# A change to a kernel

A Trainium2 kernel in raw Bass. Each change is traced through the code before it is run; then its result is given, and at the end why.

## The inputs

The reference program's inputs, by name, type and shape:

~~~text
L0_attn_x: float32 [2, 4096, 512]
L0_attn_wq: float32 [512, 512]
L0_attn_wk: float32 [512, 512]
L0_attn_wv: float32 [512, 512]
L0_attn_wo: float32 [512, 512]
L0_attn_wg1: float32 [512, 128]
L0_attn_wg2: float32 [128, 512]
L0_attn_norm_w: float32 [512]
L0_ffn_W_r: float32 [512, 512]
L0_ffn_W_k: float32 [512, 512]
L0_ffn_W_v: float32 [512, 512]
L0_ffn_mu_r: float32 [512]
L0_ffn_mu_k: float32 [512]
L0_c: float32 [2, 512]
L0_wmod: float32 [512, 3072]
~~~

## The kernel

This version passes the check below. Parts that the changes do not touch are left out, as marked.

~~~python
import concourse.bass as bass
from concourse import mybir
from contextlib import ExitStack
F32 = mybir.dt.float32
F32R = mybir.dt.float32r
I32 = mybir.dt.int32
ALU = mybir.AluOpType
ACT = mybir.ActivationFunctionType
P = 128
B, T, E = 2, 4096, 512
H = 4
KT = E // P
TB = 256
NC = TB // P
NB = B * T // TB
# ... lines 16 to 27 left out
def adaln_kernel(nc, x, wq, wk, wv, wo, wg1, wg2, norm_w, W_r, W_k, W_v, mu_r, mu_k, c, wmod, out):
# ... lines 29 to 32 left out
    def at(name, shape, kb, dt=F32):
        return nc.alloc_sbuf_tensor_at(name, shape, dt, offset=base + int(kb * 1024))
    def sem(ctx, name):
        return ctx.enter_context(nc.semaphore(name))
# ... lines 37 to 39 left out
    with ExitStack() as top:
        bank = [top.enter_context(nc.psum_tensor(f"bank{n}", [P, 512], F32)) for n in range(6)]
        lvl2 = top.enter_context(nc.psum_tensor("lvl2", [P, 1024], F32))
# ... lines 43 to 49 left out
        mhalf = at("mhalf", [P, NC], 1.25)
# ... lines 51 to 61 left out
        for name, kt, n, kb in (("q", KT, E, 30), ("k", KT, E, 46), ("v", KT, E, 62), ("o", KT, E, 78),
                                ("g1", KT, P, 94), ("g2", 1, E, 98)):
# ... lines 64 to 74 left out
    for ch in range(NC):
# ... lines 76 to 79 left out
    for ch in range(NC):
# ... lines 81 to 84 left out
def ln_rstd(pool, ln, mhalf, n):
    pool.wait_ge(ln["ve_ready"], n + 1)
    pool.tensor_tensor(out=ln["rs"][:, :], in0=ln["ve"][:, :], in1=mhalf[:, :], op=ALU.pow).then_inc(ln["rstd"], 1)
def ln_apply(dve, ln, n):
    dve.wait_ge(ln["rstd"], n + 1)
    for ch in range(NC):
# ... lines 91 to 93 left out
def fresh(n):
    return n % BPB == 0
# ... lines 96 to 105 left out
def blocks(nc, at, sem, wait, env):
    bank, lbank, ident, mhalf, masks, ident32 = (
        env[n] for n in ("bank", "lbank", "ident", "mhalf", "masks", "ident32"))
    W, gab, scl, sft, xf, x2d, of = (env[n] for n in ("W", "gab", "scl", "sft", "xf", "x2d", "of"))
    ln, xs, xn = (env[n] for n in ("ln", "xs", "xn"))
    mur, muk = (env["vec"][:, (B + n) * KT:(B + n + 1) * KT] for n in (1, 2))
    cT, nw = env["vec"][:, 0:B * KT], env["vec"][:, B * KT:(B + 1) * KT]
    lvl2, wmod, ones = (env[n] for n in ("lvl2", "wmod", "ones"))
    LAST = NB - 1
    SA, CA, GA, SB, CB, GB = range(6)
    MODS = (CA, SA, GA, GB, CB, SB)
    with ExitStack() as ctx:
        mod_raw = {v: at(f"mod_raw{v}", [P, KT, E], kb) for v, kb in ((CA, 78), (SA, 86), (GA, 178), (GB, 186), (CB, 78), (SB, 86))}
        w_raw = {"q": at("raw_q", [P, KT, E], 170), "k": at("raw_k", [P, KT, E], 18), "v": at("raw_v", [P, KT, E], 160),
# ... lines 120 to 132 stand in the diff
        mod_in = [sem(ctx, f"mod_in{n}") for n in range(6)]
        w_in, w_hi, w_lo = ({name: sem(ctx, f"w{name}_{what}") for name in w_raw} for what in ("in", "hi_set", "lo_set"))
        mod_cols, mod_set, gates_sb, mag, sgn, floor, gates_set, diag_set, gates_spread, gab_set = (
            sem(ctx, n) for n in ("mod_cols", "mod_set", "gates_sb", "mag", "sgn", "floor", "gates_set", "diag_set", "gates_spread", "gab_set"))
# ... lines 137 to 139 left out
        hT = [at(f"hT_{part}", [P, KT, TB], 106 + 4 * i, F32R) for i, part in enumerate(("hi", "lo"))]
# ... lines 141 to 146 left out
        V = [at(f"V{n}", [P, NC, E], 142 + 4 * n) for n in range(2)]
        og = [at(f"og{n}", [P, NC, E], 150 + 4 * n) for n in range(2)]
        g1 = [at(f"g1_{part}", [P, TB], 158 + i, F32R) for i, part in enumerate(("hi", "lo"))]
# ... lines 150 to 152 left out
        T = {2: Tot[:, 0:512], 8: TS[:, 0:128], 32: TS[:, 256:288], 64: TS[:, 288:304], 128: TS[:, 304:312]}
# ... lines 154 to 171 left out
        rl = at("rl", [P, KT, TB], 138)
# ... lines 173 to 177 left out
        mm = {n: sem(ctx, f"mm_{n}") for n in ("t1", "q", "k", "v", "g1", "gate", "lvl", "kt", "o", "ds", "t2", "wo",
                                               "fk", "fr", "fv")}
        h_full, q_sig, k_f, v_sb, g1_hi, gate_sb, kt_sb, ogt_hi, merged_act, qf_sb = (
            sem(ctx, n) for n in ("h_full", "q_sig", "k_f", "v_sb", "g1_hi", "gate_sb", "kt_sb", "ogt_hi", "merged_act", "qf_sb"))
        h_hi, q_sb, qodd, f_eq, f_sb, level, merged, g1_lo, ogt_lo, s_mid, s_new, og_sb, sto_s, varo, ve_o, y_sb = (
            sem(ctx, n) for n in ("h_hi", "q_sb", "qodd", "f_eq", "f_sb", "level", "merged", "g1_lo", "ogt_lo",
# ... lines 184 to 189 left out
        relu, ka_hi, h_sb, r_sig, xk_hi, xr_hi = (sem(ctx, n) for n in ("relu", "ka_hi", "h_sb", "r_sig", "xk_hi_s", "xr_hi_s"))
        halo, diff, xk_f, xr_f, xk_lo, xr_lo, sq, ka_lo, rv = (
            sem(ctx, n) for n in ("halo", "diff", "xk_f", "xr_f", "xk_lo_s", "xr_lo_s", "sq", "ka_lo_s", "rv"))
# ... lines 193 to 201 left out
        with nc.Block() as block:
            @block.sync
            def _(sp):
# ... lines 205 to 216 left out
                def rows_in(dst, src, done):
                    sp.dma_start(dst[:, :, :], src.rearrange("(k p) n -> p k n", p=P)).then_inc(done, 16)
                def mod_load(v):
                    rows_in(mod_raw[v], wmod[:, v * E:(v + 1) * E], mod_in[v])
                sp.dma_start(vrows[0:B * KT, :], env["c"].rearrange("b (k p) -> (b k) p", p=P)).then_inc(small_in, 16)
# ... lines 222 to 238 stand in the diff
                for n in range(2 * NB - 1):
                    if n == 0:
                        sp.wait_ge(w_lo["k"], 2)
# ... lines 242 to 245 left out
                    if n == LAST - 1:
                        sp.wait_ge(fw_lo["k"], KT)
                        sp.dma_start(raw["v"][:, :, :], env["W_v"].rearrange("(k p) n -> p k n", p=P)).then_inc(raw_in["v"], 16)
# ... lines 249 to 255 left out
            def _(pool):
                def rstd_o(n):
                    pool.wait_ge(ve_o, n + 1)
                    pool.tensor_tensor(out=rso[:, :], in0=veo[:, :], in1=mhalf[:, :], op=ALU.pow).then_inc(rstdo, 1)
# ... lines 260 to 263 left out
                def gate_b(m, ch):
                    pool.wait_ge(r_sig, 2 * m + ch + 1)
                    if m == 0:
                        pool.wait_ge(gab_set, 4)
                    pool.tensor_tensor(out=r[:, ch, :], in0=r[:, ch, :], in1=gab[:, m // BPB + B, :], op=ALU.mult).then_inc(r_gb, 1)
# ... lines 269 to 300 left out
                pool.memset(ident[:, :], 0.0).then_inc(step_pool, 1)
                pool.memset(mhalf[:, :], -0.5).then_inc(step_pool, 1)
                pool.memset(mean_m[:, :], 1.0 / E).then_inc(step_pool, 1)
                pool.memset(ones[:, :], 1.0).then_inc(step_pool, 1)
                pool.memset(maskf[:, :, :], 1.0).then_inc(step_pool, 1)
                pool.wait_ge(step_pool, 5)
# ... lines 307 to 310 left out
                pool.tensor_tensor(out=nwm[:, :, :], in0=mean_m[:, :].unsqueeze(1).to_broadcast([P, KT, P]),
                                   in1=nw.unsqueeze(2).to_broadcast([P, KT, P]), op=ALU.mult).then_inc(nwm_set, 1)
                for n, m in enumerate(LEVELS[:5]):
                    nb = 64 // m
                    view = maskf[:, n, :].rearrange("p (n m) -> p n m", m=m)
                    pool.affine_select(out=view, in_=view, compare_op=ALU.is_ge, fill=0.0, base=0,
                                       pattern=[[-2 * m, nb], [0, m]], channel_multiplier=1).then_inc(step_pool, 1)
                    pool.wait_ge(step_pool, 6 + 2 * n)
                    pool.affine_select(out=view, in_=view, compare_op=ALU.is_ge, fill=0.0, base=m - 1,
                                       pattern=[[2 * m, nb], [0, m]], channel_multiplier=-1).then_inc(step_pool, 1)
# ... lines 321 to 327 left out
            def _(act):
                def h_affine(n):
                    act.wait_ge(h_lo, n) if n > 0 else None
                    for k in range(KT):
                        if k % 2 == 0:
                            act.wait_ge(mm["t1"], 2 * n + k // 2 + 1)
                        src = bank[5 - 5 * (k // 2)][:, (k % 2) * TB:(k % 2 + 1) * TB]
                        act.activation(hF[:, k, :], src, ACT.Identity, scale=scl[0][:, n // BPB, k:k + 1],
                                       bias=sft[0][:, n // BPB, k:k + 1]).then_inc(h_full, 1)
                def h2_affine(m, banks):
                    act.wait_ge(halo, m + 1)
                    for k in range(KT):
                        if k % 2 == 0:
                            act.wait_ge(mm["t1"], 2 * (NB + m) + k // 2 + 1)
# ... lines 342 to 344 left out
                def q_gate(n, par, pair):
                    act.wait_ge(mm["q"], 2 * n + pair + 1)
                    act.activation(Q[par][:, 4 * pair:4 * pair + 4, :, :],
                                   bank[2 + pair][:, :].rearrange("p (g b t) -> p g b t", b=QB, t=32),
                                   ACT.Sigmoid).then_inc(q_sig, 1)
                def k_and_f(n, par, pair):
                    act.wait_ge(mm["k"], 2 * n + pair + 1)
                    act.activation(K[par][:, 4 * pair:4 * pair + 4, :].rearrange("p g t -> p (g t)"), bank[4 + pair][:, :], ACT.Sigmoid)
                    act.activation(f[:, 4 * pair:4 * pair + 4, :].rearrange("p g t -> p (g t)"), bank[4 + pair][:, :],
                                   ACT.Sigmoid, scale=-1.0).then_inc(k_f, 1)
                def v_copy(n, par, ch):
                    act.wait_ge(mm["v"], 2 * n + ch + 1)
                    act.copy(V[par][:, ch, :], bank[ch][:, :]).then_inc(v_sb, 1)
                def g1_high(n):
                    act.wait_ge(mm["g1"], n + 1)
                    act.copy(g1[0][:, :], bank[2][:, 0:TB]).then_inc(g1_hi, 1)
                def gate(n, par, ch):
                    wait(act, sto_s, 2 * (n - 1))
                    act.wait_ge(mm["gate"], 2 * n + ch + 1)
                    act.activation(og[par][:, ch, :], bank[ch][:, :], ACT.Sigmoid).then_inc(gate_sb, 1)
# ... lines 365 to 367 left out
                def spread_diagonal(n):
                    act.wait_ge(merged, NM * (n + 1))
                    wait(act, mm["o"], 2 * n)
                    for b in range(QB):
                        quad = slice(32 * b, 32 * b + 32)
                        last = act.copy(A[quad, :, quad], A32[quad, :, :])
                    last.then_inc(merged_act, 1)
                def merge_32(n, par):
                    act.wait_ge(mm["lvl"], NL * n + 4)
                    src = level_bank(4, par)[:, 0:G * 16].rearrange("p (g t) -> p g t", t=32)
                    for q in range(2):
                        for o in range(2):
                            tile = slice(64 * q + 32 * o, 64 * q + 32 * o + 32)
                            last = act.copy(A[64 * q:64 * q + 32, o::2, 64 * q + 32:64 * q + 64], src[tile, :, :])
                    last.then_inc(merged_act, 1)
# ... lines 383 to 394 left out
                def weight_high(name):
                    act.wait_ge(raw_in[name], 16)
                    act.wait_ge(mm[{"k": "q", "r": "k", "v": "v"}[name]], 2 * NB)
                    act.copy(F[name][0][:, :, :], raw[name][:, :, :]).then_inc(fw_hi[name], 1)
                def high(m, name):
                    ready, used, part, full, done = ((xk_f, "fk", xk, xk32, xk_hi) if name == "k" else
# ... lines 401 to 405 left out
                    act.copy(part[0][:, :, :], full[:, :, :]).then_inc(done, 1)
                def relu_of(m, pair):
                    act.wait_ge(mm["fk"], 2 * m + pair + 1)
# ... lines 409 to 418 stand in the diff
                    if m == 0:
                        act.wait_ge(fw_lo["v"], KT)
                    act.copy(ka[0][:, 2 * pair:2 * pair + 2, :], rl[:, 2 * pair:2 * pair + 2, :]).then_inc(ka_hi, 1)
                def r_sigmoid(m, ch):
                    act.wait_ge(mm["fr"], 2 * m + ch + 1)
                    wait(act, x3, 2 * m)
                    act.activation(r[:, ch, :], RR[ch][:, :], ACT.Sigmoid).then_inc(r_sig, 1)
                def gate_copy(n, src):
                    act.wait_ge(gates_spread, n + 1)
                    act.copy(gab[:, n, :], src[:, :]).then_inc(gab_set, 1)
                def attention_body(n):
# ... lines 430 to 432 left out
                            ogt_high(n - 1, ch)
                    if n == 0:
# ... lines 435 to 453 stand in the diff
                    q_final(n, par)
# ... lines 455 to 461 stand in the diff
                        gate(n + 1, 1 - par, ch)
# ... lines 463 to 470 stand in the diff
                def crossing():
                    n, par = LAST, LAST % 2
                    ogt_high(n - 1, 0)
                    ogt_high(n - 1, 1)
                    high(0, "k")
# ... lines 476 to 485 stand in the diff
                    merge_64(n, par)
# ... lines 487 to 491 left out
                    high(1, "k")
# ... lines 493 to 501 stand in the diff
                def ffn_body(m):
# ... lines 503 to 509 stand in the diff
                        h2_affine(m + 1, TT)
# ... lines 511 to 515 left out
                def split_high(name, part, of):
                    act.wait_ge(w_in[name], 16)
                    dst, src = W[name][0], w_raw[name]
                    if of == 2:
                        cols = slice(part * E // 2, (part + 1) * E // 2)
                        act.copy(dst[:, :, cols], src[:, :, cols]).then_inc(w_hi[name], 1)
                    else:
# ... lines 523 to 530 stand in the diff
                h_affine(0)
                split_high("q", 0, 2)
# ... lines 533 to 538 left out
                split_high("g1", 0, 1)
                split_high("g2", 0, 1)
                for pair in range(2):
                    k_and_f(0, 0, pair)
# ... lines 543 to 553 stand in the diff
                crossing()
                for m in range(1, NB):
                    ffn_body(m)
            @block.vector
            def _(dve):
                def h_high(n):
                    dve.wait_ge(h_full, 4 * (n + 1))
# ... lines 561 to 564 left out
                def q_silu(n, par, pair):
                    dve.wait_ge(q_sig, 2 * n + pair + 1)
                    dst = Q[par][:, 4 * pair:4 * pair + 4, :, :]
                    dve.scalar_tensor_tensor(out=dst, in0=bank[2 + pair][:, :].rearrange("p (g b t) -> p g b t", b=QB, t=32),
                                             scalar=QSCALE, in1=dst,
                                             op0=ALU.mult, op1=ALU.mult).then_inc(q_sb, 1)
                def f_signed(n, par, pair, eq):
                    dve.wait_ge(k_f, 2 * n + pair + 1)
                    dst = f[:, 4 * pair:4 * pair + 4, :].rearrange("p g t -> p (g t)")
                    wait(dve, f_sb, 2 * n + pair)
                    dve.tensor_scalar(eq, dst, 0.5, 2.0, ALU.is_equal, ALU.mult).then_inc(f_eq, 1)
                    dve.wait_ge(f_eq, 2 * n + pair + 1)
                    dve.scalar_tensor_tensor(out=dst, in0=eq, scalar=-1.0, in1=dst,
                                             op0=ALU.add, op1=ALU.mult).then_inc(f_sb, 1)
                def q_odd(n, par):
                    dve.wait_ge(f_sb, 2 * (n + 1))
                    dve.wait_ge(q_sb, 2 * (n + 1))
                    dve.tensor_tensor(out=Qo[par], in0=Q[par][:, :, :, 1::2],
                                      in1=f[:, :, :].rearrange("p g (b t) -> p g b t", b=QB)[:, :, :, 1::2],
                                      op=ALU.mult).then_inc(qodd, 1)
                def g1_low(n):
                    dve.wait_ge(g1_hi, n + 1)
                    dve.tensor_tensor(out=g1[1][:, :], in0=bank[2][:, 0:TB], in1=g1[0][:, :].bitcast(F32),
                                      op=ALU.subtract).then_inc(g1_lo, 1)
                def ogt_low(n, ch):
                    dve.wait_ge(ogt_hi, 2 * n + ch + 1)
                    dve.tensor_tensor(out=ogT[1][:, ch, :, :].rearrange("p k t -> p (k t)"), in0=bank[ch][:, :],
                                      in1=ogT[0][:, ch, :, :].rearrange("p k t -> p (k t)").bitcast(F32),
                                      op=ALU.subtract).then_inc(ogt_lo, 1)
# ... lines 594 to 600 stand in the diff
                                             in1=gab[:, n // BPB, :],
                                             op0=ALU.mult, op1=ALU.mult).then_inc(y_sb, 1)
                def first_update(n, par):
# ... lines 604 to 609 left out
                    dve.tensor_tensor(out=T[2].rearrange("p (g n) -> p g n", g=G), in0=fe, in1=f[:, :, 1::2], op=ALU.mult
                                      ).then_inc(tabs, 1)
                    dve.tensor_tensor(out=tq[:, :, :, :, 1], in0=Qo[par], in1=fq, op=ALU.mult)
                    dve.tensor_tensor(out=tq[:, :, :, :, 0], in0=tq[:, :, :, :, 0], in1=fq, op=ALU.mult)
                    dve.tensor_tensor(out=tk, in0=tk, in1=f[:, :, 1::2], op=ALU.mult).then_inc(level, 1)
# ... lines 615 to 620 left out
                def neighbours(n, i):
# ... lines 622 to 624 left out
                    dve.tensor_tensor(out=d[:, :, 0:3], in0=t[:, :, 0:3], in1=t[:, :, 1:4], op=ALU.mult).then_inc(tabs, 1)
# ... lines 626 to 634 left out
                def joint(n, i):
# ... lines 636 to 638 left out
                    dve.tensor_tensor(out=d[:, :, 3], in0=d[:, :, 0], in1=t[:, :, 2], op=ALU.mult).then_inc(tabs, 1)
                    dve.tensor_tensor(out=t[:, :, 1], in0=d[:, :, 1], in1=t[:, :, 3], op=ALU.mult).then_inc(tabs, 1)
                    dve.tensor_tensor(out=T[4 * m], in0=d[:, :, 0], in1=d[:, :, 2], op=ALU.mult).then_inc(tabs, 1)
# ... lines 642 to 679 left out
                def level_update(n, par, m, idx):
# ... lines 681 to 698 left out
                    dve.tensor_tensor(out=k, in0=k, in1=t[:, :, 1:2].to_broadcast([P, nb, m]), op=ALU.mult).then_inc(level, 1)
# ... lines 700 to 703 left out
                def diagonal(n, par):
                    dve.wait_ge(mm["lvl"], NL * n + 1)
                    wait(dve, merged_act, 3 * (n - 1) + 1)
                    dve.tensor_tensor(out=A32[:, :, :], in0=near_diagonal(par),
                                      in1=ident32[:, :].unsqueeze(1).to_broadcast([P, G, 32]), op=ALU.mult).then_inc(merged, 1)
# ... lines 709 to 715 left out
                def gated(n, ch):
                    dve.wait_ge(mm["o"], 2 * n + ch + 1)
                    dve.wait_ge(gate_sb, 2 * n + ch + 1)
                    dst = og[n % 2][:, ch, :]
                    dve.tensor_tensor(out=dst, in0=bank[2][:, :], in1=dst, op=ALU.mult).then_inc(og_sb, 1)
# ... lines 721 to 743 left out
                def shift(m, name):
                    if name == "k":
                        dve.wait_ge(h_sb, m + 1)
                        if m == 0:
                            dve.wait_ge(mm["lvl"], NL * LAST)
                            dve.wait_ge(qf_sb, LAST)
                        dve.tensor_tensor(out=dd[:, :, :], in0=h2[:, :, 1:TB + 1], in1=h2[:, :, 0:TB], op=ALU.subtract).then_inc(diff, 1)
                        dve.wait_ge(diff, m + 1)
                        if m == 0:
                            dve.wait_ge(mm["kt"], kept_before(LAST))
                    elif m == 0:
                        dve.wait_ge(mm["o"], 2 * LAST)
                        dve.wait_ge(mm["ds"], kept_before(LAST))
                    dst, mu, s = (xk32, muk, xk_f) if name == "k" else (xr32, mur, xr_f)
                    for k in range(KT):
                        last = dve.scalar_tensor_tensor(out=dst[:, k, :], in0=dd[:, k, :], scalar=mu[:, k:k + 1],
                                                        in1=h2[:, k, 0:TB], op0=ALU.mult, op1=ALU.add)
# ... lines 761 to 767 left out
                def low(m, name):
                    part, full, hi_s, lo_s = (xk, xk32, xk_hi, xk_lo) if name == "k" else (xr, xr32, xr_hi, xr_lo)
                    dve.wait_ge(hi_s, m + 1)
                    dve.tensor_tensor(out=part[1][:, :, :], in0=full[:, :, :], in1=part[0][:, :, :].bitcast(F32),
                                      op=ALU.subtract).then_inc(lo_s, 1)
                def weight_low(name, quarters):
                    hi, lo = F[name]
                    dve.wait_ge(fw_hi[name], 1)
# ... lines 776 to 781 stand in the diff
                                      in1=ka[0][:, 2 * pair:2 * pair + 2, :].bitcast(F32), op=ALU.subtract).then_inc(ka_lo, 1)
                def gated_v(m, ch):
                    dve.wait_ge(mm["fv"], 2 * m + ch + 1)
                    dve.wait_ge(r_gb, 2 * m + ch + 1)
                    dve.tensor_tensor(out=r[:, ch, :], in0=FV[ch][:, :], in1=r[:, ch, :], op=ALU.mult).then_inc(rv, 1)
                def apply_next(n):
                    dve.wait_ge(mm["t1"], 2 * n)
                    ln_apply(dve, ln, n)
                def mod_columns(n, dst, src, place, added):
                    dve.wait_ge(mod_cols, n + 1)
                    view = src[:, place * KT * B:(place + 1) * KT * B].rearrange("p (t b) -> p b t", b=B)
                    dve.tensor_scalar(dst[:, :, :], view, added, None, ALU.add).then_inc(mod_set, 1)
                def second_mods():
                    dve.wait_ge(mod_cols, 6)
                    dve.tensor_scalar(scl[1][:, :, :], bank[1][:, 16:24].rearrange("p (t b) -> p b t", b=B), 1.0, None, ALU.add)
                    dve.tensor_copy(sft[1][:, :, :], bank[1][:, 24:32].rearrange("p (t b) -> p b t", b=B))
                    for v in range(2):
                        last = dve.tensor_copy(graw[:, v * B * KT:(v + 1) * B * KT].rearrange("p (b t) -> p b t", b=B),
                                               bank[1][:, 8 * v:8 * v + 8].rearrange("p (t b) -> p b t", b=B))
                    last.then_inc(gates_sb, 1)
                    dve.wait_ge(gates_sb, 1)
                    dve.scalar_tensor_tensor(out=gmag[:, :], in0=graw[:, :], scalar=-1.0, in1=graw[:, :],
                                             op0=ALU.mult, op1=ALU.max).then_inc(mag, 1)
                    dve.tensor_scalar(gsgn[:, :], graw[:, :], 0.0, 2.0, ALU.is_ge, ALU.mult).then_inc(sgn, 1)
                    dve.wait_ge(mag, 1)
                    dve.tensor_scalar(gmag[:, :], gmag[:, :], FLOOR, None, ALU.max).then_inc(floor, 1)
                    dve.wait_ge(sgn, 1)
# ... lines 809 to 815 stand in the diff
                                                        in1=mean_sb[:, :], op0=ALU.mult, op1=ALU.subtract)
                    last.then_inc(wo_centred, 1)
                def spread_ready(v):
                    dve.wait_ge(gates_set, 1)
                    dve.tensor_tensor(out=diag[v][:, :, :], in0=ident[:, :].unsqueeze(1).to_broadcast([P, B * KT, P]),
                                      in1=gmag[:, v * B * KT:(v + 1) * B * KT].unsqueeze(2).to_broadcast([P, B * KT, P]),
                                      op=ALU.mult).then_inc(diag_set, 1)
                def split_low_o(quarters):
                    dve.wait_ge(w_hi["o"], 1)
                    for k in quarters:
                        dve.tensor_tensor(out=W["o"][1][:, k, :], in0=w_raw["o"][:, k, :], in1=W["o"][0][:, k, :].bitcast(F32),
                                          op=ALU.subtract).then_inc(w_lo["o"], 1)
                def attention_body(n):
# ... lines 829 to 835 left out
                    if n > 0:
                        gated_var(n - 1)
# ... lines 838 to 844 stand in the diff
                    pair_merge(n, par, 0)
                    q_silu(n + 1, 1 - par, 0)
                    joint(n, 1)
                    q_silu(n + 1, 1 - par, 1)
# ... lines 849 to 857 stand in the diff
                        weight_low("k", [0])
                    level_update(n, par, 32, 4)
                    f_signed(n + 1, 1 - par, 1, xn[:, 0, :])
                    if n == LAST - 1:
                        weight_low("k", [1])
                    ln_stats(dve, ln, n + 2)
                    level_update(n, par, 64, 5)
                    q_odd(n + 1, 1 - par)
                    ln_var(dve, ln, n + 2)
                    apply_next(n + 2)
                    g1_low(n + 1)
# ... lines 869 to 876 stand in the diff
                        weight_low("r", [0])
                    gated(n, 0)
# ... lines 879 to 884 left out
                    if n == LAST - 1:
# ... lines 886 to 890 left out
                    if n == LAST - 1:
# ... lines 892 to 894 left out
                def crossing():
                    n, par = LAST, LAST % 2
# ... lines 897 to 918 left out
                    level_update(n, par, 32, 4)
                    weight_low("v", [0])
# ... lines 921 to 926 stand in the diff
                    ka_low(0, 0)
                    ka_low(0, 1)
# ... lines 929 to 938 left out
                    ogt_low(n, 0)
                    ln_stats(dve, ln, n + 3)
# ... lines 941 to 946 stand in the diff
                    wo_scale(n, 0, bank[2])
                    wo_scale(n, 1, bank[3])
# ... lines 949 to 954 stand in the diff
                            ln_stats(dve, ln, n + 2)
                    if m + 1 < NB:
# ... lines 957 to 969 left out
                def split_low(name, part, of):
                    dve.wait_ge(w_hi[name], part + 1)
                    hi, lo = W[name]
                    cols = slice(part * E // 2, (part + 1) * E // 2) if of == 2 else slice(0, E)
                    dve.tensor_tensor(out=lo[:, :, cols], in0=w_raw[name][:, :, cols], in1=hi[:, :, cols].bitcast(F32),
                                      op=ALU.subtract).then_inc(w_lo[name], 1)
                dve.wait_ge(vec_turned, 1)
                dve.tensor_copy(env["vec"][:, :], bank[5][:, 0:(B + 3) * KT]).then_inc(vec_sb, 1)
                dve.wait_ge(sig_ready, 1)
                dve.tensor_tensor(out=csil[:, :, :].rearrange("p b k -> p (b k)"), in0=cT, in1=csig[:, :],
                                  op=ALU.mult).then_inc(silu_ready, 1)
# ... lines 981 to 993 left out
                dve.wait_ge(w_hi["g1"], 1)
                dve.tensor_tensor(out=W["g1"][1][:, :, :], in0=w_raw["g1"][:, :, :], in1=W["g1"][0][:, :, :].bitcast(F32),
                                  op=ALU.subtract).then_inc(w_lo["g1"], 1)
# ... lines 997 to 1002 left out
                dve.wait_ge(mm["t1"], 2)
                ln_apply(dve, ln, 1)
                g1_low(0)
                dve.wait_ge(mod_cols, 2)
                dve.memset(A[:, :, :], 0.0)
                dve.wait_ge(step_pool, 5 + 2 * 5)
# ... lines 1009 to 1026 left out
            def _(pe):
# ... lines 1028 to 1032 left out
                def turn_xn(n, banks):
                    pe.wait_ge(ln["xn_ready"], n + 1)
                    for k in range(KT):
# ... lines 1036 to 1038 left out
                        if k % 2:
                            last.then_inc(mm["t1"], 1)
                def t1(n):
                    turn_xn(n, (bank[5], bank[0]))
# ... lines 1043 to 1053 left out
                def gate_rows(ch):
                    product(bank[ch][:, :], lambda a, s: g1[a][:, ch * P:(ch + 1) * P],
                            lambda b, s: W["g2"][b][:, s, :], 1).then_inc(mm["gate"], 1)
# ... lines 1057 to 1061 left out
                def wo_rows(n, ch, dst):
                    pe.wait_ge(ogt_lo, 2 * n + ch + 1)
                    product(dst[:, :], lambda a, s: ogT[a][:, ch, s, :],
                            lambda b, s: W["o"][b][:, s, :], KT).then_inc(mm["wo"], 1)
                def spread_gates(v, b, dst):
                    pe.wait_ge(diag_set, v + 1)
                    pe.matmul(dst[:, :], ones[:, :], diag[v][:, b * KT:(b + 1) * KT, :], start=True, stop=True).then_inc(gates_spread, 1)
                def near_scores(n, par):
# ... lines 1070 to 1072 left out
                    pe.wait_ge(k_f, 2 * (n + 1))
# ... lines 1074 to 1118 left out
                def output(n, par, ch):
                    from_state = ch > 0 or not fresh(n)
# ... lines 1121 to 1144 left out
                def attention_body(n):
                    par = n % 2
# ... lines 1147 to 1155 stand in the diff
                        wait(pe, y_sb, 2 * (n - 1))
                        t2(n - 1, 1 - par, 1)
# ... lines 1158 to 1161 left out
                        pe.wait_ge(mean_copied, 1)
                    pair_product(n, par, 0)
# ... lines 1164 to 1192 stand in the diff
                    g1_rows()
                    if n > 0:
                        pe.wait_ge(s_mid, n)
                        if n == 1:
                            pe.wait_ge(w_lo["o"], KT)
# ... lines 1198 to 1204 stand in the diff
                        turn_keys(n, par, ch)
                    pe.wait_ge(g1_lo, n + 2)
                    for ch in range(NC):
                        pe.wait_ge(v_sb, 2 * (n + 1) + ch + 1)
                        gate_rows(ch)
                    pe.wait_ge(merged_act, 3 * (n + 1))
                    pe.wait_ge(qf_sb, n + 1)
                    if not fresh(n):
                        pe.wait_ge(s_new, state_news(n - 1))
                    pe.wait_ge(v_sb, 2 * (n + 1))
                    pe.wait_ge(g1_lo, n + 2)
                    output(n, par, 0)
# ... lines 1217 to 1223 stand in the diff
                    pe.wait_ge(gate_sb, 2 * (n + 1) + 1)
                    t1(n + 2)
                    if n > 0:
                        pe.wait_ge(gate_sb, 2 * (n + 2))
# ... lines 1228 to 1234 stand in the diff
                def crossing():
                    n, par = LAST, LAST % 2
# ... lines 1237 to 1262 left out
                    pe.wait_ge(relu, 1)
# ... lines 1264 to 1286 left out
                    pe.wait_ge(relu, 2)
# ... lines 1288 to 1292 left out
                def ffn_body(m):
                    if m > 1:
                        pe.wait_ge(xk_lo, m + 1)
                        for d in range(KT):
                            if d % 2 == 0:
                                pe.wait_ge(relu, 2 * (m - 1) + d // 2 + 1)
# ... lines 1299 to 1303 left out
                    for ch in range(NC):
                        pe.wait_ge(r_sig, 2 * (m - 1) + ch + 1)
                        if m == 1:
                            pe.wait_ge(y_sb, 2 * LAST + ch + 1)
# ... lines 1308 to 1312 left out
                def mod_product(n, dst):
                    v = MODS[n]
                    pe.wait_ge(mod_in[v], 16)
                    place = n if n < 2 else n - 2
                    for t in range(KT):
                        col = (place * KT + t) * B
                        for k in range(KT):
                            for b in range(QB):
                                quad = slice(32 * b, 32 * b + 32)
                                last = pe.matmul(dst[quad, col:col + B], mod_raw[v][:, k, t * P + 32 * b:t * P + 32 * b + 32],
                                                 csil[:, :, k], start=(k == 0), stop=(k == KT - 1))
                    last.then_inc(mod_cols, 1)
                pe.wait_ge(const_set, 1)
                pe.wait_ge(small_in, 64)
                count = (B + 3) * KT
                pe.transpose(bank[5][:, 0:count], vrows[:, :], ident[0:count, 0:count]).then_inc(vec_turned, 1)
                pe.wait_ge(silu_ready, 1)
                mod_product(0, lbank[0])
                mod_product(1, lbank[1])
                t1(0)
                pe.wait_ge(h_lo, 1)
                for pair in range(2):
                    pe.wait_ge(w_lo["q"], pair + 1)
                    rows_of("q", pair, 2, "q")
                pe.wait_ge(h_full, 4)
                for pair in range(2):
                    pe.wait_ge(w_lo["k"], pair + 1)
                    rows_of("k", pair, 4, "k")
                pe.wait_ge(w_lo["v"], 1)
                for ch in range(NC):
                    v_rows(ch)
# ... lines 1344 to 1364 stand in the diff
                for m in range(1, NB):
                    ffn_body(m)
# ... lines 1367 to 1369 left out
def kernel(**inputs):
# ... lines 1371 to 1381 left out
    args.append(nc.dram_tensor("out_0", (B, T, E), _mybir.dt.float32, kind="ExternalOutput").ap())
# ... lines 1383 to 1385 left out
~~~

## The check

Each version is built for the chip and then run in the instruction-level simulator with its race detector on. The run must end, and the outputs must be finite and agree with the reference within bounds. A version can fail by a data race, a semaphore race, a deadlock, NaN or inf, wrong values, a read of memory that it has not written, or a refusal by the build. The simulator fills memory that was never written with NaN and refuses most reads of bytes that still belong to an earlier tile.

## Change 1, to the kernel above

~~~diff
--- before.py
+++ after.py
@@ -120,13 +120,12 @@
                  "o": at("raw_o", [P, KT, E], 194), "g1": at("raw_g1", [P, KT, P], 202), "g2": at("raw_g2", [P, 1, E], 204)}
         vrows = at("vrows", [(B + 3) * KT, P], 134)
         csig = at("csig", [P, B * KT], 134.5)
-        csil = at("csil", [P, B, KT], 1.46875)
+        csil = at("csil", [P, B, KT], 134.625)
         mean_m = at("mean_m", [P, P], 135)
         maskf = at("maskf", [P, 5, 64], 136)
         mean_sb = at("mean_sb", [P, E], 146)
         nwm = at("nwm", [P, KT, P], 148)
-        diag = [at(f"diag{n}", [P, B * KT, P], kb) for n, kb in enumerate((178, 202))]
-        warm = at("warm", [P, 1], 207.4375)
+        diag = [at(f"diag{n}", [P, B * KT, P], kb) for n, kb in enumerate((154, 186))]
         graw, gmag, gsgn = (at(name, [P, 2 * B * KT], 207.21875 + n / 16) for n, name in enumerate(("graw", "gmag", "gsgn")))
         small_in, vec_turned, vec_sb, sig_ready, silu_ready, const_set, step_pool = (
             sem(ctx, n) for n in ("small_in", "vec_turned", "vec_sb", "sig_ready", "silu_ready", "const_set", "step_pool"))
@@ -222,17 +221,11 @@
                 sp.dma_start(vrows[(B + 1) * KT:(B + 2) * KT, :], env["mu_r"].rearrange("(k p) -> k p", p=P)).then_inc(small_in, 16)
                 ln_load(sp, ln, xf, 0)
                 mod_load(CA)
-                mod_load(SA)
-                rows_in(w_raw["q"], env["wq"], w_in["q"])
                 rows_in(w_raw["k"], env["wk"], w_in["k"])
                 sp.wait_ge(mod_cols, 1)
                 rows_in(w_raw["v"], env["wv"], w_in["v"])
-                rows_in(w_raw["g1"], env["wg1"], w_in["g1"])
-                rows_in(w_raw["g2"], env["wg2"], w_in["g2"])
                 ln_load(sp, ln, xf, 1)
-                rows_in(w_raw["o"], env["wo"], w_in["o"])
                 mod_load(GA)
-                mod_load(GB)
                 mod_load(CB)
                 sp.wait_ge(mod_cols, 2)
                 mod_load(SB)
@@ -409,10 +402,6 @@
                     wait(act, ka_lo, 2 * m)
                     act.activation(rl[:, 2 * pair:2 * pair + 2, :].rearrange("p k t -> p (k t)"), KK[pair][:, :],
                                    ACT.Relu).then_inc(relu, 1)
-                def square(m, pair):
-                    part = rl[:, 2 * pair:2 * pair + 2, :].rearrange("p k t -> p (k t)")
-                    act.wait_ge(relu, 2 * m + pair + 1)
-                    act.activation(part, part, ACT.Square).then_inc(sq, 1)
                 def ka_high(m, pair):
                     act.wait_ge(sq, 2 * m + pair + 1)
                     wait(act, mm["fv"], 2 * m)
@@ -435,19 +424,20 @@
                         act.wait_ge(w_lo["v"], 1)
                     for pair in range(2):
                         q_gate(n + 1, 1 - par, pair)
+                    if n == 0:
+                        gate_copy(0, bank[0])
+                        gate_copy(1, bank[1])
                     k_and_f(n + 1, 1 - par, 0)
-                    if n == LAST - 1:
-                        weight_high("k")
-                    k_and_f(n + 1, 1 - par, 1)
-                    if n in (1, 2):
-                        gate_copy(n + 1, bank[1])
-                    v_copy(n + 1, 1 - par, 0)
-                    spread_diagonal(n)
-                    merge_32(n, par)
                     if n == 0:
                         act.wait_ge(wo_centred, 1)
                         act.wait_ge(mod_cols, 6)
                         act.copy(W["o"][0][:, :, :], w_raw["o"][:, :, :]).then_inc(w_hi["o"], 1)
+                    if n == LAST - 1:
+                        weight_high("k")
+                    k_and_f(n + 1, 1 - par, 1)
+                    v_copy(n + 1, 1 - par, 0)
+                    spread_diagonal(n)
+                    merge_32(n, par)
                     if n == LAST - 1:
                         weight_high("r")
                     v_copy(n + 1, 1 - par, 1)
@@ -455,7 +445,7 @@
                     merge_64(n, par)
                     g1_high(n + 1)
                     if n == 0:
-                        gate_copy(0, bank[3])
+                        gate_copy(2, bank[3])
                     for ch in range(chunks_kept(n)):
                         keys_turned(n, ch)
                     for ch in range(NC):
@@ -463,8 +453,8 @@
                     if n + 2 < NB:
                         h_affine(n + 2)
                     if n == 0:
-                        gate_copy(1, bank[1])
-                    if n == 2:
+                        gate_copy(3, bank[1])
+                        act.wait_ge(w_lo["o"], KT)
                         for name in "kr":
                             act.dma_start(raw[name][:, :, :], env["W_" + name].rearrange("(k p) n -> p k n", p=P)
                                           ).then_inc(raw_in[name], 16)
@@ -476,10 +466,8 @@
                     weight_high("v")
                     high(0, "r")
                     relu_of(0, 0)
-                    square(0, 0)
                     spread_diagonal(n)
                     relu_of(0, 1)
-                    square(0, 1)
                     merge_32(n, par)
                     q_final(n, par)
                     r_sigmoid(0, 0)
@@ -493,9 +481,7 @@
                     ogt_high(n, 0)
                     high(1, "r")
                     relu_of(1, 0)
-                    square(1, 0)
                     relu_of(1, 1)
-                    square(1, 1)
                     ogt_high(n, 1)
                     ka_high(1, 0)
                     ka_high(1, 1)
@@ -503,7 +489,6 @@
                     if m > 1:
                         for pair in range(2):
                             relu_of(m, pair)
-                            square(m, pair)
                         for pair in range(2):
                             ka_high(m, pair)
                     if m + 1 < NB:
@@ -523,8 +508,10 @@
                         act.copy(dst[:, :, :], src[:, :, :]).then_inc(w_hi[name], 1)
                 act.dma_start(vrows[B * KT:(B + 1) * KT, :], env["norm_w"].rearrange("(k p) -> k p", p=P)).then_inc(small_in, 16)
                 act.dma_start(vrows[(B + 2) * KT:(B + 3) * KT, :], env["mu_k"].rearrange("(k p) -> k p", p=P)).then_inc(small_in, 16)
-                act.wait_ge(step_pool, 2)
-                act.activation(warm[:, :], mhalf[:, 0:1], ACT.Sigmoid)
+                act.dma_start(mod_raw[SA][:, :, :], wmod[:, SA * E:(SA + 1) * E].rearrange("(k p) n -> p k n", p=P)).then_inc(mod_in[SA], 16)
+                for name in ("q", "g1", "g2", "o"):
+                    act.dma_start(w_raw[name][:, :, :], env["w" + name].rearrange("(k p) n -> p k n", p=P)).then_inc(w_in[name], 16)
+                act.dma_start(mod_raw[GB][:, :, :], wmod[:, GB * E:(GB + 1) * E].rearrange("(k p) n -> p k n", p=P)).then_inc(mod_in[GB], 16)
                 act.wait_ge(vec_sb, 1)
                 act.activation(csig[:, :], cT, ACT.Sigmoid).then_inc(sig_ready, 1)
                 act.wait_ge(mod_set, 2)
@@ -543,11 +530,11 @@
                 for ch in range(NC):
                     v_copy(0, 0, ch)
                 g1_high(0)
-                h_affine(1)
                 for ch in range(NC):
                     gate(0, 0, ch)
                 act.wait_ge(mean_ready, 1)
                 act.copy(mean_sb[:, :], lbank[0][:, :]).then_inc(mean_copied, 1)
+                h_affine(1)
                 for n in range(LAST):
                     attention_body(n)
                 h2_affine(0, (bank[5], bank[0]))
@@ -594,7 +581,7 @@
                 def wo_scale(n, ch, src):
                     dve.wait_ge(mm["wo"], 2 * n + ch + 1)
                     dve.wait_ge(rstdo, n + 1)
-                    if n == 0:
+                    if n == 0 or fresh(n):
                         dve.wait_ge(gab_set, 2)
                     wait(dve, x2_sb, 2 * (n - 1) + ch + 1)
                     dve.scalar_tensor_tensor(out=y[:, ch, :], in0=src[:, :], scalar=rso[:, ch:ch + 1],
@@ -776,6 +763,10 @@
                     for k in quarters:
                         dve.tensor_tensor(out=lo[:, k, :], in0=raw[name][:, k, :], in1=hi[:, k, :].bitcast(F32),
                                           op=ALU.subtract).then_inc(fw_lo[name], 1)
+                def square(m, pair):
+                    part = rl[:, 2 * pair:2 * pair + 2, :]
+                    dve.wait_ge(relu, 2 * m + pair + 1)
+                    dve.tensor_tensor(out=part, in0=part, in1=part, op=ALU.mult).then_inc(sq, 1)
                 def ka_low(m, pair):
                     dve.wait_ge(ka_hi, 2 * m + pair + 1)
                     dve.tensor_tensor(out=ka[1][:, 2 * pair:2 * pair + 2, :], in0=rl[:, 2 * pair:2 * pair + 2, :],
@@ -809,7 +800,6 @@
                     dve.wait_ge(floor, 1)
                     dve.scalar_tensor_tensor(out=gmag[:, :], in0=gsgn[:, :], scalar=-1.0, in1=gmag[:, :],
                                              op0=ALU.add, op1=ALU.mult).then_inc(gates_set, 1)
-                def centre_wo():
                     dve.wait_ge(mean_copied, 1)
                     for k in range(KT):
                         last = dve.scalar_tensor_tensor(out=w_raw["o"][:, k, :], in0=w_raw["o"][:, k, :], scalar=nw[:, k:k + 1],
@@ -838,7 +828,8 @@
                         ogt_low(n - 1, 0)
                         ogt_low(n - 1, 1)
                     else:
-                        centre_wo()
+                        second_mods()
+                        spread_ready(0)
                     neighbours(n, 1)
                     pair_update(n, par, 0)
                     variants(n, par, 1)
@@ -849,9 +840,7 @@
                     pair_update(n, par, 1)
                     pair_merge(n, par, 1)
                     if n == 0:
-                        dve.wait_ge(mod_cols, 6)
-                        second_mods()
-                        spread_ready(0)
+                        spread_ready(1)
                     dve.wait_ge(mm["t1"], 2 * (n + 2))
                     f_signed(n + 1, 1 - par, 0, xn[:, 0, :])
                     if n == LAST - 1:
@@ -869,8 +858,7 @@
                     if n == LAST - 1:
                         weight_low("k", [2, 3])
                     if n == 0:
-                        split_low_o(range(KT))
-                        spread_ready(1)
+                        split_low_o([1, 2, 3])
                     if n > 0:
                         wo_scale(n - 1, 0, bank[3])
                     if n == LAST - 1:
@@ -921,6 +909,8 @@
                     ln_stats(dve, ln, n + 2)
                     level_update(n, par, 64, 5)
                     ln_var(dve, ln, n + 2)
+                    square(0, 0)
+                    square(0, 1)
                     weight_low("v", [1, 2, 3])
                     apply_next(n + 2)
                     gated(n, 0)
@@ -941,6 +931,8 @@
                     ln_var(dve, ln, n + 3)
                     low(1, "r")
                     apply_next(n + 3)
+                    square(1, 0)
+                    square(1, 1)
                     ogt_low(n, 1)
                     ka_low(1, 0)
                     ka_low(1, 1)
@@ -949,6 +941,8 @@
                 def ffn_body(m):
                     n = NB + m
                     if m > 1:
+                        for pair in range(2):
+                            square(m, pair)
                         for pair in range(2):
                             ka_low(m, pair)
                         if m + 2 < NB:
@@ -1147,9 +1141,10 @@
                     near_scores(n, par)
                     if n == 0:
                         pe.wait_ge(gate_sb, 2)
-                        mod_product(2, bank[1])
+                        for i in range(2, 6):
+                            mod_product(i, bank[1])
                     if n == 1:
-                        pe.wait_ge(gab_set, 2)
+                        pe.wait_ge(gab_set, 4)
                     if n > 0:
                         pe.wait_ge(h_full, 4 * (n + 2))
                         t2(n - 1, 1 - par, 0)
@@ -1164,29 +1159,22 @@
                     wait(pe, s_mid, n)
                     rows_of("q", 1, 2, "q")
                     if n == 0:
-                        mod_product(3, bank[1])
+                        pe.wait_ge(h_full, 8)
+                        spread_gates(0, 0, bank[0])
+                        spread_gates(0, 1, bank[1])
                     if n > 0:
                         pe.wait_ge(s_new, state_news(n - 1))
                         pe.wait_ge(kt_sb, kept_before(n))
                     rows_of("k", 0, 4, "k")
-                    if n == 0:
-                        mod_product(4, bank[1])
                     pair_product(n, par, 1)
                     pe.wait_ge(h_full, 4 * (n + 2))
                     rows_of("k", 1, 4, "k")
-                    if n == 0:
-                        mod_product(5, bank[1])
-                    if n in (1, 2):
-                        pe.wait_ge(ogt_lo, 2 * n)
-                        spread_gates(1, n - 1, bank[1])
                     pe.wait_ge(gate_sb, 2 * (n + 1))
                     wait(pe, ogt_lo, 2 * n)
+                    if n == 0:
+                        pe.wait_ge(gab_set, 2)
                     v_rows(0)
                     level_product(n, par, 4)
-                    if n == 0:
-                        pe.wait_ge(diag_set, 1)
-                    if n in (1, 2):
-                        pe.wait_ge(gab_set, n + 2)
                     v_rows(1)
                     level_product(n, par, 5)
                     pe.wait_ge(q_sb, 2 * (n + 2))
@@ -1198,7 +1186,7 @@
                         wo_rows(n - 1, 0, bank[3])
                     else:
                         pe.wait_ge(q_sb, 2 * (n + 2))
-                        spread_gates(0, 0, bank[3])
+                        spread_gates(1, 0, bank[3])
                     pe.wait_ge(level, NU * (n + 1))
                     pe.wait_ge(k_f, 2 * (n + 2))
                     for ch in range(chunks_kept(n)):
@@ -1217,7 +1205,7 @@
                     if n > 0:
                         pe.wait_ge(y_sb, 2 * (n - 1) + 1)
                     else:
-                        pe.wait_ge(gab_set, 1)
+                        pe.wait_ge(gab_set, 3)
                     for ch in range(chunks_kept(n)):
                         state_step(n, par, ch)
                     pe.wait_ge(kt_sb, kept(n, chunks_kept(n) - 1))
@@ -1228,7 +1216,7 @@
                         wo_rows(n - 1, 1, bank[1])
                     else:
                         pe.wait_ge(gate_sb, 2 * (n + 2))
-                        spread_gates(0, 1, bank[1])
+                        spread_gates(1, 1, bank[1])
                     pe.wait_ge(s_mid, n + 1)
                     pe.wait_ge(og_sb, 2 * n + 1)
                     output(n, par, 1)
@@ -1344,21 +1332,20 @@
                 pe.wait_ge(q_sb, 1)
                 pe.wait_ge(w_lo["g1"], 1)
                 g1_rows()
-                pe.wait_ge(k_f, 2)
-                pe.wait_ge(v_sb, 1)
-                t1(1)
+                pe.wait_ge(g1_lo, 1)
+                pe.wait_ge(w_lo["g2"], 1)
+                pe.wait_ge(v_sb, 2)
+                for ch in range(NC):
+                    gate_rows(ch)
                 pe.wait_ge(mod_set, 2)
                 pe.wait_ge(nwm_set, 1)
                 pe.wait_ge(w_in["o"], 16)
                 for k in range(KT):
                     last = pe.matmul(lbank[0][:, :], nwm[:, k, :], w_raw["o"][:, k, :], start=(k == 0), stop=(k == KT - 1))
                 last.then_inc(mean_ready, 1)
-                pe.wait_ge(g1_lo, 1)
-                pe.wait_ge(w_lo["g2"], 1)
-                pe.wait_ge(v_sb, 2)
-                pe.wait_ge(h_full, 8)
-                for ch in range(NC):
-                    gate_rows(ch)
+                pe.wait_ge(k_f, 2)
+                pe.wait_ge(gate_sb, 1)
+                t1(1)
                 for n in range(LAST):
                     attention_body(n)
                 crossing()
~~~

### Trace

1. The hunks, in the diff's order.
 - Buffers: `csil` moves from 1.46875 to 134.625 KiB. `diag` moves from 178/202 to 154/186. `warm` goes.
 - SP: the loads of SA, q, g1, g2, o and GB leave this queue.
 - ACT helpers: `square` goes; `rl` and `sq` are affected.
 - ACT body: `gate_copy(0)` and `gate_copy(1)` come early from banks 0 and 1. The `W["o"][0]` copy comes before the second `k_and_f`. `gate_copy(2)` uses bank 3 and `gate_copy(3)` bank 1. A wait on `w_lo["o"]` is added, and the `raw` k/r loads go from trip 2 to trip 0.
 - ACT crossing, FFN and prologue: the squares go, six DMAs are issued here, `warm` is dropped, and `h_affine(1)` comes after the mean copy.
 - DVE: `wo_scale` waits `gab_set` also at fresh n. `square` is new. `centre_wo` is folded into `second_mods`, which runs early. The two `spread_ready` calls move. `split_low_o(range(KT))` becomes `split_low_o([1, 2, 3])`.
 - PE: mod products 2 to 5 run together, the four `spread_gates` all run in trip 0, and `gate_rows`, the mean matmul and `t1(1)` are reordered.

2. `csil` is [P,2,4] F32, 32 bytes. `vrows` fills 134 to 134.5 and `csig` 134.5 to 134.53125, so `csil` at 134.625 to 134.65625 lies clear of both and of `mean_m` at 135. Does a later attention buffer cover 134.625 before `mod_product(5, ...)` reads it? The buffers declared in lines 141 to 146 are left out, so this stays undecided.

3. `diag` is 8*128*4 = 4096 bytes. `diag[0]` at 154 to 158 is exactly `og[1]`. Can the gate of block 1 overwrite it before PE has read it? `gate(1, 1, ch)` waits `act.wait_ge(mm["gate"], 2 * n + ch + 1)`, that is 3 and 4. `gate_rows` for block 1 follows `spread_gates(0, 0, bank[0])` and `spread_gates(0, 1, bank[1])` on PE, and the Trainium skill's TensorE page says MATMULs complete in program order. `gate_copy` also waits for both spreads. The overlap closes. `diag[1]` at 186 to 190 is in GB's raw buffer; `spread_ready(1)` follows `dve.wait_ge(mod_cols, 6)`, after GB's product. That closes too.

4. The moved loads keep one load per semaphore: `mod_in[SA]`, `mod_in[GB]` and the four `w_in` each receive 16. CB at 78 follows `mod_cols` 1 and SB at 86 follows `mod_cols` 2, so CA and SA are read first. Does dropping the `mod_cols` gate from g1, g2, o and GB matter? Their destinations span 186 to 206. Other early users of that span are left out, so nothing can be charged.

5. Mod products in trip 0: PE waits `gate_sb` 2, then runs i = 2 to 5 into bank 1. Columns are 0:8, 8:16, 16:24 and 24:32, which match `second_mods`. The old gate data of bank 1 has been read at `gate_sb` 2. `mod_cols` reaches 6 with no wait for DVE in between. `mean_copied` comes from ACT in the prologue: PE's mean matmul follows `gate_rows`, and ACT's mean copy follows both gates. No cycle there.

6. Spread order on PE is (0,0), (0,1), (1,0), (1,1), with destinations bank 0, 1, 3, 1. ACT reads 0: bank 0, 1: bank 1, 2: bank 3, 3: bank 1, each at `gates_spread` n+1. Indices agree. Bank 0 is overwritten after `h_full` 8, so `h_affine(1)` has finished with it. Bank 1 is overwritten after `diag_set` 1, which follows the DVE reads and the `gates_sb` wait. `v_rows(0)` waits `gab_set` 2. The waits of 3 before bank reuse and 4 in trip 1 match the increments.

7. ACT at the middle of trip 0: `wo_centred` comes from the end of `second_mods`. This is before `spread_ready(0)` on DVE, and its needs are met by step 5. ACT then copies `W["o"][0]` at 78 to 86; `mod_cols` 6 means CB has been read. `w_hi["o"]` becomes 1. Moving it ahead of `k_and_f(1, 1, 1)` makes no wait on itself.

8. Now `w_lo["o"]`. Its increment is inside `for k in quarters:`, one `.then_inc(w_lo["o"], 1)` per quarter. The passing call is `split_low_o(range(KT))`: 4 increments, matching PE's `pe.wait_ge(w_lo["o"], KT)` at n == 1. After the change the call is `split_low_o([1, 2, 3])`: k = 1, 2, 3, so the value ends at 3. Is quarter 0 done elsewhere? The diff adds no `split_low_o([0])`. The generic `split_low` in the prologue takes a name, but a call with "o" would wait on `w_hi["o"]`, which ACT sets only in `attention_body(0)`; in the DVE prologue that would hang the passing kernel. Lines 829 to 835 and 879 to 884 of the DVE body are left out and unchanged. An unseen call there would have given the passing kernel a fifth increment on top of a complete split, and nothing printed points to one.

9. Following the value 3: at the end of ACT's `attention_body(0)`, after `gate_copy(3, bank[1])`, stands the new `act.wait_ge(w_lo["o"], KT)`, needing 4. ACT stops here. It has not issued the `raw` DMAs for "kr" or begun trip 1. PE in trip 1 also reaches `pe.wait_ge(w_lo["o"], KT)` before `wo_rows(0, 0, bank[3])`, and needs ACT's `q_gate(2, ...)`, `k_and_f(2, ...)` and gates. DVE in trip 1 waits for `q_sig` of block 2, which ACT never raises. No later instruction increments `w_lo["o"]`. `W["o"][1][:, 0, :]` also never receives its low part and keeps bytes of the SB load, but PE never reads it.

10. The squares move to DVE. `relu` m,pair is waited on before the in-place multiply, and `sq` rises once for each, as before. Both inputs and the output are SBUF F32 in the same partitions, which is legal. In crossing, `square(0, 0)` and `square(0, 1)` precede `weight_low("v", [1, 2, 3])`. ACT issues `weight_high("v")` before `relu_of(0, 0)`, and `ka_high` waits for `sq` later, so no cycle is made. `relu_of` still waits `ka_lo`. Closed, though the run does not get this far.

11. `wo_scale` with `n == 0 or fresh(n)` waits `gab_set` 2, which is already reached by `gate_copy(1)`. This is harmless.

12. Weighing: the one certain fault is the missing quarter 0 of the low split, leaving `w_lo["o"]` at 3 against waits for 4 on ACT and PE, on every schedule. The possible overlap of `csil` with an undeclared attention buffer is only an open question and would show as a race earlier. The forecast is a hang in which ACT stops at the end of its first attention trip and the others run dry behind it.

Verdict before the run: it deadlocks (chance of passing: 3 in 100).

### Result

The version deadlocked.

~~~text
DeadlockException: Deadlock detected!
simulate(): machine quiescent with 20 timeline(s) still parked — deadlock:
  core 0 I-11358: parked on SemWait { wait: SyncWait { sync_type: semaphore, id: 224, ant_name: Some("x_set"), wait_mode: sem_ge_imm, wait_value: Some(4), wait_reg: None }, receive_overhead_ns: 12 }
  core 0 I-1213: parked on SemWait { wait: SyncWait { sync_type: semaphore, id: 135, ant_name: Some("wo_lo_set"), wait_mode: sem_ge_imm, wait_value: Some(4), wait_reg: None }, receive_overhead_ns: 4 }
  core 0 I-173: parked on SemWait { wait: SyncWait { sync_type: semaphore, id: 195, ant_name: Some("x2_sb"), wait_mode: sem_ge_imm, wait_value: Some(2), wait_reg: None }, receive_overhead_ns: 0 }
  core 0 I-4096: parked on SemWait { wait: SyncWait { sync_type: semaphore, id: 174, ant_name: Some("ogt_hi"), wait_mode: sem_ge_imm, wait_value: Some(1), wait_reg: None }, receive_overhead_ns: 7 }
  core 0 I-523: parked on SemWait { wait: SyncWait { sync_type: semaphore, id: 104, ant_name: Some("ln_ve_ready"), wait_mode: sem_ge_imm, wait_value: Some(4), wait_reg: None }, receive_overhead_ns: 35 }
[cut]
~~~

## Trying a fix

Steps 8 and 9 found this fault: I-1213 waits for `wo_lo_set` at 4, while `split_low_o([1, 2, 3])` raises it only to 3. The DVE wait for `ogt_hi` at 1 is `ogt_low(0, 0)` of trip 1, behind the stopped ACT. Quarter 0 must be restored.

~~~diff
--- before.py
+++ after.py
@@ -859,5 +859,5 @@
                         weight_low("k", [2, 3])
                     if n == 0:
-                        split_low_o([1, 2, 3])
+                        split_low_o(range(KT))
                     if n > 0:
                         wo_scale(n - 1, 0, bank[3])
~~~

Four increments meet both waits for 4, and the low part of quarter 0 is written before `wo_rows(0, 0, bank[3])`. The call waits for `w_hi["o"]`, which ACT raises earlier in trip 0, so no cycle appears. Remaining risks are faults that the stop hid: the early `raw` loads over unprinted addresses, and the squares on DVE in the crossing. The `csil` move was already exercised in trip 0 without a report. Chance of passing: 84 in 100.

The patched version passed the check.

The pass confirms that the missing quarter was the only fault that the check could see; the moved squares, the early `raw` loads and the `csil` address went through in the same run, none tested alone. The patched version was not run on a chip. The patch cures the fault by restoring one line, so it gives up splitting off quarter 0. A separate `split_low_o([0])` elsewhere in trip 0, after `w_hi["o"]` is raised, would be another repair. On DVE it must stand after `spread_ready(0)`, because ACT raises `w_hi["o"]` only after `gate_copy(0, bank[0])`, which needs that call.

## Why change 1 failed

The rule that decides the case comes from the code: a wait for KT needs one increment for each of the KT quarters. Before the change, `range(KT)` supplied them all in one call. Lowering the waits to 3 would have left `W["o"][1][:, 0, :]` holding SB bytes. A chip would hang too (not run); the Trainium skill's page on debugging hangs lists unsatisfiable semaphore waits as a usual cause.

The trace in hindsight. The forecast of a deadlock was right, and steps 8 and 9 decided it.

Step 9 is false on two followers. "PE in trip 1 also reaches `pe.wait_ge(w_lo["o"], KT)`": `wait(pe, ogt_lo, 2 * n)`, which asks for 2, stands before it, and `ogt_lo` stays 0. "DVE in trip 1 waits for `q_sig` of block 2": DVE stops earlier, in `ogt_low(n - 1, 0)`.

Steps 2 and 4 left doubts that rested on left-out lines. The patched version keeps the `csil` address and the ungated loads and passes, which settles those doubts for the simulator. Step 8's guess that no unseen call supplies quarter 0 is borne out by the deadlock.

To carry over. When a change splits or moves a loop that increments a semaphore once per part, add up the parts over all remaining calls and compare the sum with every wait on that semaphore, including waits the same change adds on another engine.
